# A change to a kernel

A Trainium2 kernel in raw Bass. Each change is traced through the code before it is run; then its result is given, and at the end why.

## The inputs

From the reference program:

~~~python
kernel_name = 'mk_xattn_seq_d2_seqx_r4_1b2e32'
~~~

The reference program's inputs, by name, type and shape:

~~~text
x: float32 [16, 128, 512]
ctx_2048: float32 [16, 128, 512]
mask_BxS2_ik0: int32 [16, 128]
mask_Bx1xSxS2_ff0: float32 [16, 1, 128, 128]
L0_xattn_q_w: float32 [512, 512]
L0_xattn_q_b: float32 [512]
L0_xattn_kv_w: float32 [512, 1024]
L0_xattn_kv_b: float32 [1024]
L0_xattn_out_w: float32 [512, 512]
L0_xattn_out_b: float32 [512]
L0_xattn_postnorm_w: float32 [512]
L0_xattn_mlp_w1: float32 [512, 2048]
L0_xattn_mlp_b1: float32 [2048]
L0_xattn_mlp_w2: float32 [2048, 512]
L0_xattn_mlp_b2: float32 [512]
L1_xattn_Wq: float32 [512, 512]
L1_xattn_bq: float32 [512]
L1_xattn_Wk: float32 [512, 128]
L1_xattn_bk: float32 [128]
L1_xattn_Wv: float32 [512, 128]
L1_xattn_bv: float32 [128]
L1_xattn_Wo: float32 [512, 512]
L1_xattn_bo: float32 [512]
L1_xattn_gamma: float32 [512]
L1_xattn_beta: float32 [512]
~~~

## The kernel

This version passes the check below. Parts that the changes do not touch are left out, as marked.

~~~python
from contextlib import ExitStack
import concourse.bass as bass
from concourse import mybir
F32 = mybir.dt.float32
F32R = mybir.dt.float32r
I32 = mybir.dt.int32
ALU = mybir.AluOpType
ACT = mybir.ActivationFunctionType
AX = mybir.AxisListType
B, R, H = 16, 128, 512
P = 128
KC = H // P
# ... lines 13 to 20 left out
SB = 4
RC = 2
ROUNDS = KC // RC
HALVES = ("hi", "lo")
PASSES = ((0, 0), (0, 1), (1, 0))
class Walk:
    def __init__(self, per_step):
        self.per_step, self.n, self.it, self.steps = per_step, dict.fromkeys(per_step, 0), None, 0
    def enter(self, it, steps):
        self.it, self.steps, self.entered = it, steps, dict(self.n)
# ... lines 31 to 36 left out
    def so_far(self, name, slots=1, slot=0):
        before = (self.n[name] - slot + slots - 1) // slots
        if self.it is not None:
            assert self.per_step[name] * self.steps % slots == 0
            before = before + self.it * (self.per_step[name] * self.steps // slots)
        return before
    def use(self, name, slots=1):
        slot = self.n[name] % slots
        before = self.so_far(name, slots, slot)
        self.n[name] += 1
        return slot, before
    def event(self, name):
        return self.use(name)[1] + 1
def by_chunk(weight):
    return weight.rearrange("(k p) n -> p k n", p=P)
class Staging:
# ... lines 53 to 75 left out
    def take_hi(self, nc, act, u, targets):
        act.wait_ge(self.loaded[u % self.SLOTS], self.loads(u))
        for view, (hi, _) in targets:
            nc.scalar.activation(hi, view(self.view(u)), ACT.Copy).then_inc(self.hi, 1)
# ... lines 80 to 86 left out
def split_product(nc, out, stationary, moving, chunks, first=True, last=True):
    for k in range(chunks):
        for a, b in PASSES:
            mm = nc.tensor.matmul(out, stationary(a, k), moving(b, k),
                                  start=first and k == 0 and (a, b) == PASSES[0],
                                  stop=last and k == chunks - 1 and (a, b) == PASSES[-1])
    return mm
def xattn_kernel(nc, x, ctx_rows, key_mask, add_mask, q_w0, q_b0, kv_w0, kv_b0, out_w0, out_b0, post_w0,
                 w1, b1, w2, b2, Wq, bq, Wk, bk, Wv, bv, Wo, bo, gamma, beta, out):
    with ExitStack() as top:
        ident = top.enter_context(nc.sbuf_tensor("ident", [P, P], F32))
        between = top.enter_context(nc.sbuf_tensor("between", [P, KC, B * R], F32))
        S = [top.enter_context(nc.psum_tensor(f"S{j}", [P, 512], F32)) for j in range(SB)]
        J = [top.enter_context(nc.psum_tensor(f"J{j}", [P, 512], F32)) for j in range(2)]
        O = top.enter_context(nc.psum_tensor("O", [P, 512], F32))
        T = top.enter_context(nc.psum_tensor("T", [P, 512], F32))
        banks = (S, J, O, T)
        every = slice(0, P)
        half = [slice(2 * u, 2 * u + 2) for u in range(FC // 2)]
# ... lines 106 to 115 left out
        part2 += [(2 * KW1, [(every, slice(0, KW1), by_chunk(Wk)), (every, slice(KW1, 2 * KW1), by_chunk(Wv))], 1)]
        part2 += [(H, [(slice(DH1 * g, DH1 * (g + 1)), None, o_rows[g][:, half[u]]) for g in range(KV1)], 1)
                  for u in range(2)]
        staging = Staging(nc, top, [part0, part1, part2])
        attention(nc, top, staging, 0, ident, between, banks, x, ctx_rows, key_mask, q_b0,
                  (kv_b0,), out_b0, post_w0, None, None)
        mlp(nc, top, staging, between, S, J, x, b1, b2)
        attention(nc, top, staging, 1, ident, between, banks, x, ctx_rows, add_mask, bq,
                  (bk, bv), bo, gamma, beta, out)
def attention(nc, top, staging, L, ident, between, banks, x, ctx_rows, mask, q_b, kv_b, o_b,
              norm_w, norm_b, out):
    S, J, O, T = banks
    st = ExitStack()
    def sb(name, shape, dt=F32):
        return st.enter_context(nc.sbuf_tensor(f"{name}_{L}", shape, dt))
    def sem(name):
        return top.enter_context(nc.semaphore(f"{name}_{L}"))
    keys = 2 * R if L == 0 else R
    per_bank = 512 // keys
    scale = 1.0 / DH0 if L == 0 else float(DH1) ** -0.5
    KW = H if L == 0 else KV1 * DH1
    with st:
# ... lines 138 to 155 left out
        hT = [sb(f"hT{h}", [P, KC, 2, R], F32R) for h in HALVES]
        Qn = sb("Qn", [P, H])
        QT = [sb(f"QT{i}", [P, KC, R]) for i in range(2)]
        if L == 0:
            KT = [sb(f"KT{i}", [P, KC, keys]) for i in range(2)]
            V = [sb(f"V{i}", [P, 2, H]) for i in range(2)]
            mrow = [sb(f"mrow{i}", [P, R], I32) for i in range(2)]
            madd = [sb(f"madd{i}", [P, keys]) for i in range(2)]
        else:
            Kn = sb("Kn", [P, KW])
            KT = [sb(f"KT{i}", [P, 2, R]) for i in range(2)]
            V = [sb(f"V{i}", [P, SB, 2, 32]) for i in range(2)]
            madd = [sb(f"madd{i}", [P, R]) for i in range(2)]
        pr = [sb(f"pr{i}", [P, SB, 512]) for i in range(2)]
        nmax = [sb(f"nmax{i}", [P, SB * per_bank]) for i in range(2)]
        den = [sb(f"den{i}", [P, SB * per_bank]) for i in range(2)]
        rec = [sb(f"rec{i}", [P, SB * per_bank]) for i in range(2)]
        pT = sb("pT", [P, SB, 512])
        aT = [[sb(f"aT{i}{h}", [P, KC, R], F32R) for h in HALVES] for i in range(1 + L)]
# ... lines 175 to 181 left out
        consts_loaded, zeroed, prepared = map(sem, ("consts_loaded", "zeroed", "prepared"))
        rows_loaded = [sem(f"rows_loaded{i}") for i in range(2)]
        mask_loaded = [sem(f"mask_loaded{i}") for i in range(2)]
        stored = [sem(f"stored{i}") for i in range(2)]
        J_full = [sem(f"J_full{i}") for i in range(2)]
        J_taken = [sem(f"J_taken{i}") for i in range(2)]
        S_full = [sem(f"S_full{i}") for i in range(SB)]
        S_taken = [sem(f"S_taken{i}") for i in range(SB)]
        O_full, O_taken, T_full, T_taken = map(sem, ("O_full", "O_taken", "T_full", "T_taken"))
        (resid_ready, madd_ready, hT_hi, max_ready, p_ready, rec_ready, normed, aT_hi, squared,
# ... lines 192 to 199 stand in the diff
        PREPARED = 1 if L == 0 else 2
        u0 = staging.first[2 * L]
        targets = {}
        for u in range(2):
            ks = slice(2 * u, 2 * u + 2)
            targets[u0 + u] = [(whole, [w_[:, ks, :] for w_ in wq])]
            targets[staging.first[2 * L + 1] - 2 + u] = [(whole, [w_[:, ks, :] for w_ in wo])]
        if L == 0:
            def take(n):
# ... lines 209 to 214 left out
        WEIGHTS = dict(query=range(u0, u0 + 2), key=range(u0 + 2, end - 2), out=range(end - 2, end))
        def prologue(do):
            do["residual"](0, 0)
            do["turn"](0, 0, 0)
            do["turn"](0, 0, 1)
            do["weights"](WEIGHTS["query"])
            do["query"](0, 0)
            do["weights"](WEIGHTS["key"])
            do["key"](0, 0, 0)
            do["turn_query"](0, 0)
# ... lines 225 to 305 stand in the diff
        def all_entries(eng, w, do):
            prologue(do)
            entry(do, 0, 0, behind=False)
            with eng.Fori(0, (B - 4) // 2) as it:
                w.enter(it, 2)
                entry(do, it * 2 + 1, 1)
                entry(do, it * 2 + 2, 0)
                w.leave((B - 4) // 2)
# ... lines 314 to 319 stand in the diff
        with nc.Block() as block:
            @block.sync
            def _(sp):
                def load_rows(b, s):
                    sp.dma_start(rows[s][:, 0, :], ctx_rows[b]).then_inc(rows_loaded[s], 16)
                    if L == 0:
                        sp.dma_start(rows[s][:, 1, :], x[b]).then_inc(rows_loaded[s], 16)
                    else:
                        for a in range(2):
                            sp.dma_start(rows[s][:, 1, a * 256:(a + 1) * 256],
                                         between[:, 2 * s + a, bass.ds((b - s) * R, 256)])\
                                .then_inc(rows_loaded[s], 16)
                def load_mask(b, s):
                    if L == 0:
                        sp.dma_start(mrow[s][:, :], mask[b].partition_broadcast(P)).then_inc(mask_loaded[s], 16)
                    else:
                        sp.dma_start(madd[s][:, :], mask[b, 0]).then_inc(mask_loaded[s], 16)
                def load_next(b, s):
# ... lines 338 to 345 left out
                    else:
                        sp.wait_ge(max_ready, (b + 1) * (SB * ROUNDS))
# ... lines 348 to 364 left out
                with sp.Fori(0, (B - 4) // 2) as it:
# ... lines 366 to 368 left out
                for b in range(B - 4, B):
# ... lines 370 to 373 left out
                else:
                    for s in range(2):
                        sp.wait_ge(stored[s], 16 * (B // 2 + 1))
            @block.gpsimd
            def _(pool):
# ... lines 379 to 386 left out
                if L == 0:
                    pool.dma_start(bk_part[:, :, :], kv_b[0].rearrange("(c p two) -> p c two", p=P, two=2))\
                        .then_inc(consts_loaded, 16)
                    pool.memset(ident[:, :], 0.0).then_inc(zeroed, 1)
                    for s in range(2):
                        pool.memset(madd[s][:, R:2 * R], 0.0).then_inc(zeroed, 1)
                    pool.wait_ge(zeroed, 3)
                    pool.affine_select(out=ident[:, :], in_=ident[:, :], compare_op=ALU.not_equal,
                                       fill=1.0, base=0, pattern=[[-1, P]], channel_multiplier=1)\
                        .then_inc(prepared, 1)
                else:
                    for s in range(2):
                        pool.memset(V[s][:, :, :, :], 0.0).then_inc(prepared, 1)
                pool.wait_ge(consts_loaded, CONSTS)
# ... lines 401 to 410 stand in the diff
                                           ALU.mult).then_inc(normed, 1)
                def residual(b, s):
                    _, n = w.use("entry", 2)
                    if not isinstance(b, int) or b >= 2:
                        pool.wait_ge(nrm_ready, b - 1)
                    pool.wait_ge(rows_loaded[s], (n + 1) * (16 * ROW_LOADS))
                    pool.tensor_tensor(resid[s][:, :], rows[s][:, 1, :], bo_all[:, :], ALU.add)\
                        .then_inc(resid_ready, 1)
                def norm(b, s):
                    if L == 1:
                        _, n = w.use("done", 2)
                        pool.wait_ge(nrm_ready, b + 1)
                        pool.wait_ge(stored[s], (n + 1) * 16)
                        pool.tensor_tensor(fin[s][:, :], nrm[:, :], nw_all[:, :], ALU.mult).then_inc(scaled, 1)
                        pool.wait_ge(scaled, b + 2)
                        pool.tensor_tensor(fin[s][:, :], fin[s][:, :], nb_all[:, :], ALU.add)\
                            .then_inc(fin_ready, 1)
                def other(*_):
                    pass
# ... lines 430 to 436 stand in the diff
                act.wait_ge(consts_loaded, CONSTS)
                def weights(us):
                    for u in us:
                        staging.take_hi(nc, act, u, targets[u])
                def turn(b, s, kind):
                    _, n = w.use("T")
                    act.wait_ge(T_full, n + 1)
                    nc.scalar.activation(hT[0][:, :, kind, :], T[:, :].rearrange("p (k r) -> p k r", k=KC),
                                         ACT.Copy).then_inc(hT_hi, 1)
                def query(b, s):
                    w.use("J")
                def key(b, s, c):
                    j, n = w.use("J", 2)
                    if L == 0:
                        act.wait_ge(J_full[j], n + 1)
                        nc.scalar.activation(KT[s][:, c, :], J[j][:, 0:keys], ACT.Identity,
                                             bias=bk_part[:, c, 0:1]).then_inc(J_taken[j], 1)
                def value(b, s, kind):
                    w.use("J")
                def turn_query(b, s):
                    _, n = w.use("T")
                    act.wait_ge(T_full, n + 1)
# ... lines 459 to 471 stand in the diff
                    slot = r % 2
                    act.wait_ge(max_ready, w.event("exp"))
                    for h in range(per_bank):
                        part = pr[slot][:, j, h * keys:(h + 1) * keys]
                        at = slice(j * per_bank + h, j * per_bank + h + 1)
                        last = nc.scalar.activation(part, part, ACT.Exp, bias=nmax[slot][:, at],
                                                    accum_out=den[slot][:, at])
                    last.then_inc(p_ready, 1)
                def probs(b, s, r):
                    _, n = w.use("S")
                    for j in range(1, SB, 2):
                        act.wait_ge(S_full[j], n + 1)
                        nc.scalar.activation(pT[:, j, :], S[j][:, :], ACT.Copy).then_inc(S_taken[j], 1)
                def output(b, s):
                    j, n = w.use("J", 2)
                    if L == 0:
                        act.wait_ge(J_taken[j], n + 1)
                        nc.scalar.activation(squares[:, :], res[:, :], ACT.Square, accum_out=stat[:, 0:1])\
                            .then_inc(squared, 1)
                def finish(b, s):
                    if L == 0:
                        _, n = w.use("T")
                        act.wait_ge(T_full, n + 1)
                        nc.scalar.activation(between[:, :, bass.ds(b * R, R)],
                                             T[:, :].rearrange("p (k r) -> p k r", k=KC),
                                             ACT.Copy).then_inc(T_taken, 1)
                def other(*_):
                    pass
# ... lines 500 to 506 stand in the diff
                if L == 1:
                    halves = ident[:, :].rearrange("p (m a d) -> p a m d", a=2, d=DH1)
                    for a in range(2):
                        last = nc.vector.tensor_reduce(parity[:, a:a + 1], halves[:, a], AX.XY, ALU.add)
                        last.then_inc(zeroed, 1)
                dve.wait_ge(consts_loaded, CONSTS)
                dve.wait_ge(prepared, PREPARED)
                def weights(us):
                    for u in us:
                        staging.take_lo(nc, dve, u, targets[u])
                def turn(b, s, kind):
                    if L == 0 and kind == 0:
                        _, n = w.use("entry", 2)
                        dve.wait_ge(mask_loaded[s], (n + 1) * 16)
                        nc.vector.tensor_scalar(madd[s][:, 0:R], mrow[s][:, :], 0.0, NEG, ALU.is_equal,
                                                ALU.mult).then_inc(madd_ready, 1)
                    _, n = w.use("T")
                    dve.wait_ge(T_full, n + 1)
                    dve.wait_ge(hT_hi, w.event("hT"))
                    nc.vector.tensor_tensor(hT[1][:, :, kind, :], T[:, :].rearrange("p (k r) -> p k r", k=KC),
                                            hT[0][:, :, kind, :].bitcast(F32), ALU.subtract)\
                        .then_inc(T_taken, 1)
                def query(b, s):
                    j, n = w.use("J", 2)
                    dve.wait_ge(J_full[j], n + 1)
                    if L == 0:
                        nc.vector.tensor_tensor(Qn[:, :], J[j][:, :], bq_all[:, :], ALU.add)\
                            .then_inc(J_taken[j], 1)
                    else:
                        def by_group(t):
                            return t[:, :].rearrange("p (g c d) -> p g c d", c=GROUPS1, d=DH1)
                        nc.vector.tensor_tensor(Qn[:, :].rearrange("p (c g d) -> p g c d", c=GROUPS1, d=DH1),
                                                by_group(J[j]), by_group(bq_all), ALU.add)\
                            .then_inc(J_taken[j], 1)
                def key(b, s, c):
                    j, n = w.use("J", 2)
                    if L == 1:
                        dve.wait_ge(J_full[j], n + 1)
                        nc.vector.tensor_tensor(Kn[:, :], J[j][:, 0:KW], bkv_all[:, 0:KW], ALU.add)
                        for a in range(2):
                            def heads(t):
                                return t[:, KW:2 * KW].rearrange("p (m a d) -> p a m d", a=2, d=DH1)[:, a]
                            last = nc.vector.tensor_tensor(V[s][:, :, a, a * DH1:(a + 1) * DH1],
                                                           heads(J[j]), heads(bkv_all), ALU.add)
                        last.then_inc(J_taken[j], 1)
                def value(b, s, kind):
                    j, n = w.use("J", 2)
                    dve.wait_ge(J_full[j], n + 1)
                    nc.vector.tensor_tensor(V[s][:, kind, :], J[j][:, :],
                                            bkv_all[:, :].rearrange("p (f two) -> p f two", two=2)[:, :, 1],
                                            ALU.add).then_inc(J_taken[j], 1)
# ... lines 558 to 568 stand in the diff
                            _, m = w.use("entry", 2)
# ... lines 570 to 591 stand in the diff
                        dve.wait_ge(S_full[j], n + 1)
                        nc.vector.tensor_copy(pT[:, j, :], S[j][:, :]).then_inc(S_taken[j], 1)
                def values(b, s, r):
                    hi, lo = (t[:, RC * r:RC * (r + 1), :] for t in aT[s if L else 0])
                    result = O[:, 0:RC * R].rearrange("p (c r) -> p c r", c=RC)
                    _, n = w.use("O")
                    dve.wait_ge(O_full, n + 1)
# ... lines 599 to 606 stand in the diff
                        .then_inc(J_taken[j], 1)
                def inverse_root():
                    m, y, t, h = (stat[:, c:c + 1] for c in (1, 2, 3, 10))
                    nc.vector.tensor_scalar(h, m, -0.5, None, ALU.mult)
                    nc.vector.tensor_scalar(t.bitcast(I32), m.bitcast(I32), 1, None, ALU.logical_shift_right)\
                        .then_inc(small, 1)
                    dve.wait_ge(small, w.event("small"))
                    nc.vector.tensor_scalar(y.bitcast(I32), t.bitcast(I32), -1.0, float(0x5F3759DF), ALU.mult,
                                            ALU.add).then_inc(small, 1)
                    dve.wait_ge(small, w.event("small"))
                    for _ in range(NEWTON):
                        nc.vector.scalar_tensor_tensor(t, y, h, y, ALU.mult, ALU.mult).then_inc(small, 1)
                        dve.wait_ge(small, w.event("small"))
                        nc.vector.scalar_tensor_tensor(y, t, 1.5, y, ALU.add, ALU.mult).then_inc(small, 1)
                        dve.wait_ge(small, w.event("small"))
                def norm(b, s):
                    done = w.event("normed")
                    if L == 0:
                        dve.wait_ge(squared, done)
                        nc.vector.tensor_scalar(stat[:, 1:2], stat[:, 0:1], 1.0 / H, EPS, ALU.mult, ALU.add)\
                            .then_inc(small, 1)
                        dve.wait_ge(small, w.event("small"))
                        inverse_root()
# ... lines 630 to 637 stand in the diff
                            stat[:, c:c + 1] for c in (5, 6, 8, 9, 11, 12))
                        nc.vector.tensor_tensor(stat[:, 0:1], mean_e, mean_o, ALU.add)
                        nc.vector.scalar_tensor_tensor(var, var_e, H * EPS, var_o, ALU.add, ALU.add)
                        nc.vector.tensor_tensor(gap, mean_e, mean_o, ALU.subtract).then_inc(small, 1)
                        dve.wait_ge(small, w.event("small"))
                        nc.vector.tensor_scalar(stat[:, 0:1], stat[:, 0:1], 0.5, None, ALU.mult)
                        nc.vector.scalar_tensor_tensor(stat[:, 13:14], gap, 0.25, gap, ALU.mult, ALU.mult)\
                            .then_inc(small, 1)
                        dve.wait_ge(small, w.event("small"))
                        nc.vector.scalar_tensor_tensor(stat[:, 1:2], var, 1.0 / H, stat[:, 13:14], ALU.mult,
                                                       ALU.add).then_inc(small, 1)
                        dve.wait_ge(small, w.event("small"))
                        inverse_root()
                        dve.wait_ge(scaled, done)
                        nc.vector.tensor_scalar(nrm[:, :], res[:, :], stat[:, 0:1], stat[:, 2:3],
                                                ALU.subtract, ALU.mult).then_inc(nrm_ready, 1)
                def finish(b, s):
                    if L == 0:
                        w.use("T")
                def other(*_):
                    pass
# ... lines 659 to 665 stand in the diff
                pe.wait_ge(prepared, PREPARED)
                def weights(us):
                    pe.wait_ge(staging.split, staging.splits(us[-1] + 1))
                def turn(b, s, kind):
                    if kind == 0:
                        _, e = w.use("entry", 2)
                        pe.wait_ge(rows_loaded[s], (e + 1) * (16 * ROW_LOADS))
                    _, n = w.use("T")
                    pe.wait_ge(T_taken, n)
                    for k in range(KC):
# ... lines 676 to 689 stand in the diff
                                           lambda h, k: hT[h][:, k, :, :], KC)
                    else:
                        mm = split_product(nc, J[j][:, 0:2 * KW], lambda h, k: hT[h][:, k, 0, :],
                                           lambda h, k: wkv[h][:, k, :], KC)
                    mm.then_inc(J_full[j], 1)
                def value(b, s, kind):
                    j, n = w.use("J", 2)
                    pe.wait_ge(J_taken[j], n)
# ... lines 698 to 719 stand in the diff
                            if c == 0:
                                pe.wait_ge(S_taken[j], n)
                            strip = slice(32 * j, 32 * (j + 1))
                            k_ap = KT[s][strip, RC * r + c, :] if L == 0 else KT[s][strip, :, :]
                            mm = nc.tensor.matmul(S[j][:, c * 256:(c + 1) * 256], QT[s][strip, RC * r + c, :],
                                                  k_ap, start=True, stop=True)
                            if c == RC - 1:
                                mm.then_inc(S_full[j], 1)
                def probs(b, s, r):
                    slot = r % 2
                    _, n = w.use("S")
                    for j in range(SB):
                        pe.wait_ge(normed, w.event("bank"))
                        pe.wait_ge(S_taken[j], n)
                        for q in range(4):
                            to = q if L == 0 else (q % 2) * 2 + q // 2
                            mm = nc.tensor.transpose(S[j][:, to * P:(to + 1) * P],
                                                     pr[slot][:, j, q * P:(q + 1) * P], ident[:, :])
                        mm.then_inc(S_full[j], 1)
                def values(b, s, r):
                    _, n = w.use("O")
                    pe.wait_ge(O_taken, n)
                    for j in range(SB):
                        pe.wait_ge(S_taken[j], w.so_far("S"))
                    if L == 0:
                        for c in range(RC):
                            for kind in range(2):
                                for j in range(SB):
                                    head = 4 * (RC * r + c) + j
                                    at = (c * 2 + kind) * R
                                    mm = nc.tensor.matmul(O[32 * j:32 * (j + 1), c * R:(c + 1) * R],
                                                          V[s][:, kind, head * DH0:(head + 1) * DH0],
                                                          pT[:, j, at:at + R], start=kind == 0, stop=kind == 1)
                    else:
                        for a in range(2):
                            for j in range(SB):
                                mm = nc.tensor.matmul(O[32 * j:32 * (j + 1), 0:RC * R], V[s][:, j, a, :],
                                                      pT[:, j, a * RC * R:(a + 1) * RC * R],
                                                      start=a == 0, stop=a == 1)
                    mm.then_inc(O_full, 1)
                def output(b, s):
                    pe.wait_ge(O_taken, w.event("done") * ROUNDS)
                    j, n = w.use("J", 2)
                    pe.wait_ge(J_taken[j], n)
                    split_product(nc, J[j][:, :], lambda h, k: aT[s if L else 0][h][:, k, :], lambda h, k: wo[h][:, k, :], KC)\
                        .then_inc(J_full[j], 1)
                def finish(b, s):
                    if L == 0:
                        _, n = w.use("T")
                        pe.wait_ge(T_taken, n)
                        pe.wait_ge(nrm_ready, w.so_far("done"))
                        for k in range(KC):
                            mm = nc.tensor.transpose(T[:, k * R:(k + 1) * R], nrm[:, k * P:(k + 1) * P], ident[:, :])
                        mm.then_inc(T_full, 1)
                def other(*_):
                    pass
# ... lines 776 to 782 stand in the diff
    RING = 4
    st = ExitStack()
    def sb(name, shape, dt=F32):
        return st.enter_context(nc.sbuf_tensor(f"{name}_m", shape, dt))
    def sem(name):
        return top.enter_context(nc.semaphore(f"{name}_m"))
    with st:
        up = [sb(f"up{h}", [P, KC, FF], F32R) for h in HALVES]
        down = [sb(f"down{h}", [P, FC, H], F32R) for h in HALVES]
# ... lines 792 to 798 left out
        J_full = [sem(f"J_full{i}") for i in range(2)]
        J_taken = [sem(f"J_taken{i}") for i in range(2)]
# ... lines 801 to 805 left out
        PER_PAIR = dict(J=FC, g=FC, pair=1, n=1)
# ... lines 807 to 812 left out
        def all_pairs(eng, w, prepare, pair):
            prepare(0, 0)
            pair(0, 0, True, True)
            with eng.Fori(0, (PAIRS - 2) // 2) as it:
                w.enter(it, 2)
                pair(it * 2 + 1, 1, True, False)
                pair(it * 2 + 2, 0, True, False)
                w.leave((PAIRS - 2) // 2)
            pair(PAIRS - 1, 1, False, False)
        with nc.Block() as block:
# ... lines 823 to 840 left out
            def _(pool):
                pool.dma_start(b2_all[:, :], b2.partition_broadcast(P)).then_inc(consts_loaded, 16)
                with nc.allow_non_contiguous_dma(reason="2048 bias values, one per partition and chunk"):
# ... lines 844 to 852 left out
            def _(act):
                w = Walk(PER_PAIR)
                act.wait_ge(consts_loaded, 32)
                def prepare(i, t):
                    nc.scalar.activation(nT[t][0][:, :, :], between[:, :, bass.ds(i * PR, PR)], ACT.Copy)\
                        .then_inc(n_hi, 1)
                def pair(i, t, ahead, first):
# ... lines 860 to 862 left out
                    for f in range(FC):
                        if first and f + EARLY < 2 * (FC // 2):
                            staging.take_hi(nc, act, u0 + f + EARLY, targets[u0 + f + EARLY])
                        j, n = w.use("J", 2)
                        slot = f % RING
                        act.wait_ge(J_full[j], n + 1)
                        nc.scalar.activation(g[slot][:, :], J[j][:, 0:PR], ACT.Gelu_apprx_tanh,
                                             bias=b1_part[:, f, :]).then_inc(J_taken[j], 1)
                        act.wait_ge(J_taken[j], n + 1)
                        nc.scalar.activation(gs[slot][0][:, :], g[slot][:, :], ACT.Copy).then_inc(g_hi, 1)
                        if ahead and f == FC // 2:
                            prepare(i + 1, 1 - t)
                all_pairs(act, w, prepare, pair)
            @block.vector
            def _(dve):
                w = Walk(PER_PAIR)
                for bank in range(SB):
                    dve.nop().then_inc(A_taken[bank], 1)
                def prepare(i, t):
                    dve.wait_ge(n_hi, w.event("n"))
                    nc.vector.tensor_tensor(nT[t][1][:, :, :], between[:, :, bass.ds(i * PR, PR)],
                                            nT[t][0][:, :, :].bitcast(F32), ALU.subtract).then_inc(n_split, 1)
                def pair(i, t, ahead, first):
# ... lines 886 to 888 left out
                    for f in range(FC):
                        if first and f + EARLY < 2 * (FC // 2):
                            staging.take_lo(nc, dve, u0 + f + EARLY, targets[u0 + f + EARLY])
                        slot = f % RING
                        dve.wait_ge(g_hi, w.event("g"))
                        nc.vector.tensor_tensor(gs[slot][1][:, :], g[slot][:, :], gs[slot][0][:, :].bitcast(F32),
                                                ALU.subtract).then_inc(g_split, 1)
                        if ahead and f == FC // 2:
                            prepare(i + 1, 1 - t)
                    _, n = w.use("pair", 2)
                    for r in range(2):
                        bank = 2 * t + r
                        dve.wait_ge(resid_ready[r], i + 1)
                        dve.wait_ge(A_full[bank], n + 1)
                        nc.vector.tensor_tensor(between[:, 2 * r:2 * r + 2, bass.ds(i * PR, PR)],
                                                S[bank][:, :].rearrange("p (a c) -> p a c", a=2),
                                                resid[r][:, :].rearrange("p (a c) -> p a c", a=2), ALU.add)\
                            .then_inc(A_taken[bank], 1)
                all_pairs(dve, w, prepare, pair)
            @block.tensor
            def _(pe):
# ... lines 910 to 912 left out
                def pair(i, t, ahead, first):
                    _, m = w.use("pair", 2)
                    pe.wait_ge(n_split, i + 1)
                    def up_product(f):
                        j, n = w.use("J", 2)
                        pe.wait_ge(J_taken[j], n)
                        if first:
                            pe.wait_ge(staging.split, staging.splits(u0 + 2 * (f // 2) + 1))
                        split_product(nc, J[j][:, 0:PR], lambda h, k: up[h][:, k, f * P:(f + 1) * P],
                                      lambda h, k: nT[t][h][:, k, :], KC).then_inc(J_full[j], 1)
                    for f in range(LAG):
                        up_product(f)
                    for f in range(FC):
                        if f + LAG < FC:
                            up_product(f + LAG)
                        pe.wait_ge(g_split, w.event("g"))
                        if first:
                            pe.wait_ge(staging.split, staging.splits(u0 + 2 * (f // 2) + 2))
                        for r in range(2):
                            bank = 2 * t + r
                            if f == 0:
                                pe.wait_ge(A_taken[bank], m + 1)
                            mm = split_product(nc, S[bank][:, :],
                                               lambda h, k: gs[f % RING][h][:, r * R:(r + 1) * R],
                                               lambda h, k: down[h][:, f, :], 1, f == 0, f == FC - 1)
                            if f == FC - 1:
                                mm.then_inc(A_full[bank], 1)
                all_pairs(pe, w, prepare, pair)
# ... lines 941 to 945 left out
_OUTS = [((B, R, H), "float32")]
def kernel(**inputs):
# ... lines 948 to 953 left out
    for name in _INS:
        a = _np.ascontiguousarray(inputs[name])
        arrays[f"in_{name}"] = a
        args.append(nc.dram_tensor(f"in_{name}", a.shape, _mybir.dt.from_np(a.dtype), kind="ExternalInput").ap())
    for i, (shape, dtype) in enumerate(_OUTS):
        dt = _mybir.dt.from_np(_np.dtype(dtype))
        args.append(nc.dram_tensor(f"out_{i}", shape, dt, kind="ExternalOutput").ap())
# ... lines 961 to 963 left out
~~~

## The check

Each version is built for the chip and then run in the instruction-level simulator with its race detector on. The run must end, and the outputs must be finite and agree with the reference within bounds. A version can fail by a data race, a semaphore race, a deadlock, NaN or inf, wrong values, a read of memory that it has not written, or a refusal by the build. The simulator fills memory that was never written with NaN and refuses most reads of bytes that still belong to an earlier tile.

## Change 1, to the kernel above

~~~diff
--- before.py
+++ after.py
@@ -192,8 +192,8 @@
          small, nrm_ready, scaled, fin_ready) = map(
             sem, ("resid_ready", "madd_ready", "hT_hi", "max_ready", "p_ready", "rec_ready", "normed",
                   "aT_hi", "squared", "small", "nrm_ready", "scaled", "fin_ready"))
-        PER_STEP = dict(J=8 if L == 0 else 3, S=2 * ROUNDS, O=ROUNDS, T=2 + 1 + 1, entry=1, hT=2,
-                        round=ROUNDS, exp=SB * ROUNDS, bank=SB * ROUNDS, aT=ROUNDS, done=1, normed=1,
+        PER_STEP = dict(J=8 if L == 0 else 4, S=2 * ROUNDS, O=ROUNDS, T=2 + 1 + (1 - L), entry=1, hT=2,
+                        pair=2 * ROUNDS, exp=SB * ROUNDS, bank=SB * ROUNDS, aT=ROUNDS, done=1, normed=1,
                         small=(1 if L == 0 else 4) + 2 + 2 * NEWTON)
         ROW_LOADS = 2 if L == 0 else 3
         CONSTS = 16 * (5 if L == 0 else 6)
@@ -225,81 +225,84 @@
             if L == 0:
                 for c in range(1, KC):
                     do["key"](0, 0, c)
+            else:
+                do["turn_key"](0, 0)
+            do["projected"](0, 0)
+            do["scores"](0, 0, 0)
+            if L == 0:
                 for kind in range(2):
                     do["value"](0, 0, kind)
-            else:
-                do["turn_key"](0, 0)
-            do["scores"](0, 0, 0)
+            for pair in range(2):
+                do["mask"](0, 0, 0, pair)
             do["weights"](WEIGHTS["out"])
-            for j in range(SB):
-                do["exp"](0, 0, 0, j)
             for kind in range(2):
                 do["turn"](1, 1, kind)
             do["residual"](1, 1)
         def first_round(do, b, s, ahead, behind):
             o = 1 - s
-            do["normalise"](b, s, 0)
+            if behind:
+                do["probs"](b - 1, o, 1)
+            do["exp"](b, s, 0, 0)
+            if ahead:
+                do["query"](b + 1, o)
+            do["exp"](b, s, 0, 1)
             do["scores"](b, s, 1)
-            if L == 0:
-                if behind:
-                    do["output"](b - 1, o)
-                if ahead:
-                    do["query"](b + 1, o)
-            do["probs"](b, s, 0)
-            do["exp"](b, s, 1, 0)
-            if L == 1 and ahead:
-                do["query"](b + 1, o)
+            do["mask"](b, s, 1, 0)
+            do["normalise"](b, s, 0, 0)
+            if L == 1 and behind:
+                do["values"](b - 1, o, 1)
+            do["exp"](b, s, 0, 2)
             if ahead:
                 do["key"](b + 1, o, 0)
-            if L == 0 and behind:
-                do["norm"](b - 1, o)
-                if ahead:
-                    do["residual"](b + 1, o)
-            do["exp"](b, s, 1, 1)
-            if ahead:
                 do["turn_query"](b + 1, o)
                 if L == 0:
                     do["key"](b + 1, o, 1)
-            do["exp"](b, s, 1, 2)
-            if L == 0 and behind:
-                do["finish"](b - 1, o)
+            do["exp"](b, s, 0, 3)
+            do["mask"](b, s, 1, 1)
             if ahead:
                 if L == 0:
                     do["key"](b + 1, o, 2)
                 else:
                     do["turn_key"](b + 1, o)
-            do["exp"](b, s, 1, 3)
+            do["normalise"](b, s, 0, 1)
+            if L == 0 and behind:
+                do["values"](b - 1, o, 1)
             if L == 0 and ahead:
                 do["key"](b + 1, o, 3)
-            do["values"](b, s, 0)
         def second_round(do, b, s, ahead, turned, behind):
             o = 1 - s
-            do["normalise"](b, s, 1)
+            do["probs"](b, s, 0)
+            do["exp"](b, s, 1, 0)
+            if ahead:
+                do["projected"](b + 1, o)
+            if behind:
+                do["output"](b - 1, o)
+            do["exp"](b, s, 1, 1)
             if ahead:
                 do["scores"](b + 1, o, 0)
-                if L == 0:
-                    do["value"](b + 1, o, 0)
-            if L == 1 and behind:
-                do["output"](b - 1, o)
-            do["probs"](b, s, 1)
+                do["mask"](b + 1, o, 0, 0)
+            do["normalise"](b, s, 1, 0)
+            do["exp"](b, s, 1, 2)
+            if L == 0 and ahead:
+                do["value"](b + 1, o, 0)
+            if L == 1 and turned:
+                do["turn"](b + 2, s, 0)
+            do["exp"](b, s, 1, 3)
             if ahead:
-                do["exp"](b + 1, o, 0, 0)
-                if L == 0:
-                    do["value"](b + 1, o, 1)
-                do["exp"](b + 1, o, 0, 1)
-            if turned:
-                do["turn"](b + 2, s, 0)
-            if ahead:
-                do["exp"](b + 1, o, 0, 2)
-            if L == 1 and behind:
+                do["mask"](b + 1, o, 0, 1)
+            do["normalise"](b, s, 1, 1)
+            if behind:
                 do["norm"](b - 1, o)
                 if ahead:
                     do["residual"](b + 1, o)
-            do["values"](b, s, 1)
-            if ahead:
-                do["exp"](b + 1, o, 0, 3)
+            if L == 0 and ahead:
+                do["value"](b + 1, o, 1)
+            do["values"](b, s, 0)
+            if behind:
+                do["finish"](b - 1, o)
             if turned:
-                do["turn"](b + 2, s, 1)
+                for kind in range(L, 2):
+                    do["turn"](b + 2, s, kind)
         def entry(do, b, s, ahead=True, turned=True, behind=True):
             first_round(do, b, s, ahead, behind)
             second_round(do, b, s, ahead, turned, behind)
@@ -314,6 +317,8 @@
             entry(do, B - 3, 1)
             entry(do, B - 2, 0, turned=False)
             entry(do, B - 1, 1, ahead=False, turned=False)
+            do["probs"](B - 1, 1, 1)
+            do["values"](B - 1, 1, 1)
             do["output"](B - 1, 1)
             do["norm"](B - 1, 1)
             do["finish"](B - 1, 1)
@@ -401,10 +406,10 @@
                 w = Walk(PER_STEP)
                 if L == 1:
                     pool.nop().then_inc(scaled, 1)
-                def normalise(b, s, r):
+                def normalise(b, s, r, pair):
                     slot = r % 2
-                    pool.wait_ge(rec_ready, w.event("round"))
-                    for j in range(SB):
+                    pool.wait_ge(rec_ready, w.event("pair"))
+                    for j in (2 * pair, 2 * pair + 1):
                         part = pr[slot][:, j, :].rearrange("p (h k) -> p h k", k=keys)
                         by = rec[slot][:, j * per_bank:(j + 1) * per_bank]
                         pool.tensor_tensor(part, part, by.unsqueeze(2).broadcast_to([P, per_bank, keys]),
@@ -430,7 +435,8 @@
                 all_entries(pool, w, dict(normalise=normalise, residual=residual, norm=norm, turn=other,
                                           weights=other, query=other, key=other, turn_query=other,
                                           turn_key=other, value=other, scores=other, exp=other, probs=other,
-                                          values=other, output=other, finish=other))
+                                          values=other, output=other, finish=other, mask=other,
+                                          projected=other))
             @block.scalar
             def _(act):
                 w = Walk(PER_STEP)
@@ -459,13 +465,13 @@
                     nc.scalar.activation(QT[s][:, :, :], T[:, :].rearrange("p (k r) -> p k r", k=KC),
                                          ACT.Copy).then_inc(T_taken, 1)
                 def turn_key(b, s):
-                    _, n = w.use("T")
+                    j, n = w.use("J", 2)
                     act.wait_ge(zeroed, 2)
-                    act.wait_ge(T_full, n + 1)
+                    act.wait_ge(J_full[j], n + 1)
                     for a in range(2):
-                        last = nc.scalar.activation(KT[s][:, a, :], T[:, 0:R], ACT.Copy,
+                        last = nc.scalar.activation(KT[s][:, a, :], J[j][:, 0:R], ACT.Copy,
                                                     scale=parity[:, a:a + 1])
-                    last.then_inc(T_taken, 1)
+                    last.then_inc(J_taken[j], 1)
                 def scores(b, s, r):
                     w.use("S")
                 def exp(b, s, r, j):
@@ -500,7 +506,7 @@
                 all_entries(act, w, dict(weights=weights, turn=turn, query=query, key=key, value=value,
                                          turn_query=turn_query, turn_key=turn_key, scores=scores, exp=exp,
                                          probs=probs, output=output, finish=finish, normalise=other,
-                                         values=other, norm=other, residual=other))
+                                         values=other, norm=other, residual=other, mask=other, projected=other))
             @block.vector
             def _(dve):
                 w = Walk(PER_STEP)
@@ -558,11 +564,13 @@
                 def turn_query(b, s):
                     w.use("T")
                 def turn_key(b, s):
-                    w.use("T")
+                    w.use("J")
+                scored = {}
                 def scores(b, s, r):
-                    slot, _ = w.use("round", 2)
-                    _, n = w.use("S")
-                    if r == 0:
+                    _, scored[r] = w.use("S")
+                def mask(b, s, r, pair):
+                    slot, n = r % 2, scored[r]
+                    if r == 0 and pair == 0:
                         if L == 0:
                             dve.wait_ge(madd_ready, b + 1)
                         else:
@@ -570,22 +578,23 @@
                             dve.wait_ge(mask_loaded[s], (m + 1) * 16)
                     def part(j):
                         return pr[slot][:, j, :].rearrange("p (h k) -> p h k", k=keys)
-                    for j in range(SB):
+                    for j in (2 * pair, 2 * pair + 1):
                         dve.wait_ge(S_full[j], n + 1)
                         nc.vector.scalar_tensor_tensor(
                             part(j), S[j][:, :].rearrange("p (h k) -> p h k", k=keys), scale,
                             madd[s][:, :].unsqueeze(1).broadcast_to([P, per_bank, keys]),
                             ALU.mult, ALU.add).then_inc(S_taken[j], 1)
-                    for j in range(SB):
+                    for j in (2 * pair, 2 * pair + 1):
                         dve.wait_ge(S_taken[j], n + 1)
                         nc.vector.tensor_reduce(nmax[slot][:, j * per_bank:(j + 1) * per_bank], part(j),
                                                 AX.X, ALU.max, negate=True).then_inc(max_ready, 1)
-                def normalise(b, s, r):
+                def normalise(b, s, r, pair):
                     slot = r % 2
-                    for j in range(SB):
+                    sums = slice(pair * 2 * per_bank, (pair + 1) * 2 * per_bank)
+                    for j in range(2):
                         last = w.event("bank")
                     dve.wait_ge(p_ready, last)
-                    nc.vector.reciprocal(rec[slot][:, :], den[slot][:, :]).then_inc(rec_ready, 1)
+                    nc.vector.reciprocal(rec[slot][:, sums], den[slot][:, sums]).then_inc(rec_ready, 1)
                 def probs(b, s, r):
                     _, n = w.use("S")
                     for j in range(0, SB, 2):
@@ -599,8 +608,10 @@
                     nc.vector.tensor_copy(hi, result).then_inc(aT_hi, 1)
                     dve.wait_ge(aT_hi, w.event("aT"))
                     nc.vector.tensor_tensor(lo, result, hi.bitcast(F32), ALU.subtract).then_inc(O_taken, 1)
+                added = []
                 def output(b, s):
                     j, n = w.use("J", 2)
+                    added[:] = [(J_taken[j], n + 1)]
                     dve.wait_ge(resid_ready, b + 1)
                     dve.wait_ge(J_full[j], n + 1)
                     nc.vector.tensor_tensor(res[:, :], J[j][:, :], resid[s][:, :], ALU.add)\
@@ -630,8 +641,7 @@
                         nc.vector.scalar_tensor_tensor(nrm[:, :], res[:, :], stat[:, 2:3], nw_all[:, :],
                                                        ALU.mult, ALU.mult).then_inc(nrm_ready, 1)
                     else:
-                        for j in range(2):
-                            dve.wait_ge(J_taken[j], w.so_far("J", 2, j))
+                        dve.wait_ge(*added[0])
                         nc.vector.bn_stats(stat[:, 4:10], res[:, :]).then_inc(small, 1)
                         dve.wait_ge(small, w.event("small"))
                         mean_e, var_e, mean_o, var_o, gap, var = (
@@ -659,7 +669,8 @@
                 all_entries(dve, w, dict(weights=weights, turn=turn, query=query, key=key, value=value,
                                          turn_query=turn_query, turn_key=turn_key, scores=scores,
                                          normalise=normalise, probs=probs, values=values, output=output,
-                                         norm=norm, finish=finish, exp=other, residual=other))
+                                         norm=norm, finish=finish, exp=other, residual=other, mask=mask,
+                                         projected=other))
             @block.tensor
             def _(pe):
                 w = Walk(PER_STEP)
@@ -676,14 +687,17 @@
                         mm = nc.tensor.transpose(T[:, k * R:(k + 1) * R], rows[s][:, kind, k * P:(k + 1) * P],
                                                  ident[:, :])
                     mm.then_inc(T_full, 1)
+                natural = {}
                 def query(b, s):
                     pe.wait_ge(T_taken, w.so_far("T"))
                     j, n = w.use("J", 2)
+                    natural["query"] = (J_taken[j], n + 1)
                     pe.wait_ge(J_taken[j], n)
                     split_product(nc, J[j][:, :], lambda h, k: hT[h][:, k, 1, :], lambda h, k: wq[h][:, k, :], KC)\
                         .then_inc(J_full[j], 1)
                 def key(b, s, c):
                     j, n = w.use("J", 2)
+                    natural["key"] = (J_taken[j], n + 1)
                     pe.wait_ge(J_taken[j], n)
                     if L == 0:
                         mm = split_product(nc, J[j][:, 0:keys], lambda h, k: wk[h][:, k, c * P:(c + 1) * P],
@@ -698,22 +712,22 @@
                     split_product(nc, J[j][:, :], lambda h, k: hT[h][:, k, kind, :],
                                   lambda h, k: wv[h][:, k, :], KC).then_inc(J_full[j], 1)
                 def turn_query(b, s):
-                    for i in range(2):
-                        pe.wait_ge(J_taken[i], w.so_far("J", 2, i))
+                    pe.wait_ge(*natural["query"])
                     _, n = w.use("T")
                     pe.wait_ge(T_taken, n)
                     for c in range(KC):
                         mm = nc.tensor.transpose(T[:, c * R:(c + 1) * R], Qn[:, c * P:(c + 1) * P], ident[:, :])
                     mm.then_inc(T_full, 1)
                 def turn_key(b, s):
-                    _, n = w.use("T")
-                    pe.wait_ge(T_taken, n)
-                    nc.tensor.transpose(T[:, 0:R], Kn[:, :], ident[:, :]).then_inc(T_full, 1)
-                def scores(b, s, r):
+                    pe.wait_ge(*natural["key"])
+                    j, n = w.use("J", 2)
+                    pe.wait_ge(J_taken[j], n)
+                    nc.tensor.transpose(J[j][:, 0:R], Kn[:, :], ident[:, :]).then_inc(J_full[j], 1)
+                def projected(b, s):
                     for i in range(2):
                         pe.wait_ge(J_taken[i], w.so_far("J", 2, i))
-                    if r == 0:
-                        pe.wait_ge(T_taken, w.so_far("T"))
+                    pe.wait_ge(T_taken, w.so_far("T"))
+                def scores(b, s, r):
                     _, n = w.use("S")
                     for c in range(RC):
                         for j in range(SB):
@@ -776,7 +790,8 @@
                 all_entries(pe, w, dict(weights=weights, turn=turn, query=query, key=key, value=value,
                                         turn_query=turn_query, turn_key=turn_key, scores=scores,
                                         probs=probs, values=values, output=output, finish=finish,
-                                        normalise=other, exp=other, norm=other, residual=other))
+                                        normalise=other, exp=other, norm=other, residual=other,
+                                        mask=other, projected=projected))
 def mlp(nc, top, staging, between, S, J, x, b1, b2):
     PAIRS, PR = B // 2, 2 * R
     LAG = 2
~~~

### Trace

**1. Hunks, in order.**
- `PER_STEP`: for L=1, J goes 3 to 4 and T goes 4 to 3; `round` becomes `pair=4`.
- Schedule: `mask` is split from `scores`, and `projected` is added. `probs(b-1,1)` and `values(b-1,1)` move into the next entry. At L=0, `output`, `norm`, `finish` and `residual` move to the second round.
- `all_entries`: a tail `probs` and `values` for B-1.
- Pool `normalise`: two banks per call, touching `rec_ready`, `normed`, `pr`.
- Scalar `turn_key`: reads a J bank instead of T.
- Vector `turn_key`, `scores`, `mask`, `normalise`: touch S banks, `S_taken`, `max_ready`, `nmax`, `den`, `rec`.
- Vector `output`/`norm`: wait on the recorded `added[0]`.
- Tensor `query`/`key`/`turn_query`/`turn_key`: recorded waits in `natural`; the key transpose goes into J.
- Tensor `projected`: takes over the waits on `J_taken` and `T_taken` from `scores`.
- Handler dictionaries: gain `mask` and `projected`.

**2. Counts.** L=0 uses J for query 1, key 4, value 2, output 1, which is 8. L=1 uses query, key, turn_key, output, which is 4. T at L=0 is two turns, turn_query and finish, 4; at L=1 it is 3. S is two scores plus two probs, 4. `pair` has four `normalise` calls per entry on Pool; `bank` advances 2 per Vector `normalise`, 8 per entry. For two entries every J total is even. All agree.

**3. Names recorded in Python.** Can `scored`, `natural` or `added` go stale across the loop edge? `scored[1]` is set by `scores(b,s,1)` and used by both masks of the same first round. `scored[0]` is set by `scores(b+1,o,0)` and used within the same second round. `query`/`turn_query` and `key`/`turn_key` lie within one first round, `output`/`norm` within one second round. Each value is set before use in the same trip, so `it` is correct.

**4. `pr`, `nmax`, `den`, `rec` at L=0.** Does `mask(b,s,1,0)` overwrite `pr[1]` while `probs(b-1,o,1)` reads it? It waits `dve.wait_ge(S_full[j], n + 1)` for `scores(b,s,1)`, which Tensor issues after those transposes; the Trainium skill's tensor engine page states that matmuls complete in program order. `mask(b+1,o,0,0)` is covered likewise by `scores(b+1,o,0)` behind `probs(b,s,0)`. `nmax[0]` is rewritten only after `normalise(b,s,0,1)` waited `p_ready` for all four exps. `rec[0]` is rewritten after scores that follow `pe.wait_ge(normed, w.event("bank"))`. These close.

**5. `aT` and V at L=0.** There is one `aT` pair. `values(b-1,o,1)` fills chunks 2 and 3, `output(b-1,o)` reads all, and `values(b,s,0)` refills chunks 0 and 1. On Vector, `output` waits `J_full[j]` before that refill, so the readers have finished. `value(b+1,o,·)` writes V[o] after a `J_full` that follows `values(b-1,o,1)` on Tensor.

**6. Waits of the moved `values`, L=0.** The unchanged Tensor line is `pe.wait_ge(S_taken[j], w.so_far("S"))` for all four j. `so_far` with one slot returns every S use so far, including a just-issued `scores`, not only the last `probs`. In first round b, S runs `probs(b-1,1)`, then `scores(b,1)`, so the wait also covers the masks of `scores(b,1)`.
At L=0 Vector's order is `mask(b,s,1,0)`, `normalise(b,s,0,0)`, `mask(b,s,1,1)`, `normalise(b,s,0,1)`, `values(b-1,o,1)`. Both masks come before Vector's `values`, so all four banks are taken. In the second round, `mask(b+1,o,0,0)` and `mask(b+1,o,0,1)` both precede `values(b,s,0)`. L=0 closes.

**7. The same wait at L=1.** Is there an equal order? The branch `if L == 1 and behind: do["values"](b - 1, o, 1)` stands after `normalise(b,s,0,0)` and before `do["mask"](b, s, 1, 1)`.
First case, b=1, the first loop trip. S uses:
- `scores(0,0)` 1, `scores(0,1)` 2, `probs(0,0)` 3, `scores(1,0)` 4 through entry 0;
- `probs(0,1)` 5, `scores(1,1)` 6 in entry 1.

Tensor reaches `values(0,0,1)` with `so_far("S")` = 6 and waits `S_taken[0..3]` >= 6.
- Banks 0 and 1 reach 6 by `mask(1,1,1,0)`, whose loop is `for j in (2 * pair, 2 * pair + 1)`.
- Banks 2 and 3 have 5: two masks, `probs(0,0)`, `mask(1,1,0,1)`, `probs(0,1)`. The sixth is only in `mask(1,1,1,1)`.

Vector's queue after `mask(1,1,1,0)` is `normalise(1,1,0,0)`, then `values(0,0,1)`, which begins `dve.wait_ge(O_full, n + 1)`. Before that batch `O_full` is 1, from `values(0,0,0)`; here n is 1, so the wait needs 2. The second increment is `mm.then_inc(O_full, 1)` at the end of Tensor's blocked `values(0,0,1)`. Vector cannot pass on to `mask(1,1,1,1)`.

**8. Can anything else break the cycle?** The printed increments of `S_taken` are Vector's `mask` and `probs` (even banks) and Scalar's `probs` (odd banks). Scalar's next `probs`, `probs(1,1,0)`, waits a later `S_full` from Tensor, which is blocked. A hidden extra increment of `S_taken` would also defeat Vector's own `dve.wait_ge(S_taken[j], n + 1)` before its reduce, so a preset count does not fit the printed lines. `O_full` is incremented only by Tensor's `values`. The cycle stands: Tensor waits for Vector's mask of banks 2 and 3, and Vector waits for Tensor's `O_full`.

**9. Remaining places.** The new `turn_key` reads J at 128 fp32 columns, which fits one bank; Scalar may read PSUM, and `J_taken[j]` is incremented once after two copies. The Kn write has no increment of its own, but the later V add increments `J_taken`, which `natural["key"]` waits for. `projected` precedes `scores(b+1,o,0)` and covers KT and QT. `residual(b+1,o)` waits `nrm_ready` >= b, which `norm(b-1)` supplies just before. No earlier fault appears.

**10. Weighing.** L=0 and the MLP show no fault in the printed lines. In the second attention block at b=1, Tensor and Vector block each other on every schedule. The forecast is a hang, met before any wrong output can be compared.

Verdict before the run: it deadlocks (chance of passing: 3 in 100).

### Result

The version deadlocked.

~~~text
DeadlockException: Deadlock detected!
simulate(): machine quiescent with 17 timeline(s) still parked — deadlock:
  core 0 I-5279: parked on SemWait { wait: SyncWait { sync_type: semaphore, id: 192, ant_name: Some("max_ready_1"), wait_mode: sem_ge_imm, wait_value: Some(16), wait_reg: None }, receive_overhead_ns: 0 }
  core 0 I-5430: parked on SemWait { wait: SyncWait { sync_type: semaphore, id: 194, ant_name: Some("rec_ready_1"), wait_mode: sem_ge_reg, wait_value: None, wait_reg: Some("Pool_tmp_5427") }, receive_overhead_ns: 35 }
  core 0 I-5680: parked on SemWait { wait: SyncWait { sync_type: semaphore, id: 187, ant_name: Some("T_full_1"), wait_mode: sem_ge_reg, wait_value: None, wait_reg: Some("Activation_tmp_5677") }, receive_overhead_ns: 8 }
  core 0 I-6140: parked on SemWait { wait: SyncWait { sync_type: semaphore, id: 185, ant_name: Some("O_full_1"), wait_mode: sem_ge_reg, wait_value: None, wait_reg: Some("DVE_tmp_6137") }, receive_overhead_ns: 7 }
[cut]
~~~

## Trying a fix

Step 7 found this fault: the parked `O_full_1` wait is Vector's `values`; the `max_ready_1` wait for 16 lacks `mask(1,1,1,1)`. The message is cut before Tensor's `S_taken` wait. Tensor's `values` must await only the copies of its own `probs`, preserving the new schedule.

~~~diff
--- before.py
+++ after.py
@@ -743,4 +743,5 @@
                     slot = r % 2
                     _, n = w.use("S")
+                    natural["probs"] = n + 1
                     for j in range(SB):
                         pe.wait_ge(normed, w.event("bank"))
@@ -755,5 +756,5 @@
                     pe.wait_ge(O_taken, n)
                     for j in range(SB):
-                        pe.wait_ge(S_taken[j], w.so_far("S"))
+                        pe.wait_ge(S_taken[j], natural["probs"])
                     if L == 0:
                         for c in range(RC):
~~~

At b=1 Tensor now waits for 5, which the copies of `probs(0,0,1)` supply. Later mask increments follow `scores`, which waited for those copies, so the smaller count stays unambiguous. Each `probs` and its `values` share a trip, so the recorded expression is current. The risk is a second L=1 fault hidden by the hang, perhaps in left-out loading lines; the printed queues show no other cycle, so passing is likely. Chance of passing: 87 in 100.

The patched version passed the check.

The run confirms that the kernel now ends with agreeing outputs and no reported race; the patched version was not run on a chip. The patch cures the fault: `values` waits for the copies that fill `pT`, and no mask of a later `scores`. It only lowers a count, so it adds no order and takes back no part of the change, and the printed lines show no other place to mend. Both hunks form one repair, tested together.

## Why change 1 failed

The rule comes from the code: a wait must not need an increment that can only follow a signal which the waiting engine gives after that wait.

In the kernel before the change the same count was safe: `probs` was the last S use before `values`, and Vector's `scores` had emptied all four banks earlier in its queue. A chip would hang too: the Trainium skill's PSUM page calls VectorE's queue strict FIFO, and matmuls start in program order.

The trace in hindsight. Step 7 decided it, and its counts hold. The parked `rec_ready_1` and `T_full_1` waits fit Pool at `normalise(1,1,0,1)` and Scalar at `turn_query` for the next entry. Step 8 partly rested on left-out lines when it excluded preset increments of `S_taken`; the deadlock, and the passing patch that changes this wait alone, settle that doubt. Steps 6 and 9 cleared the first block and the remaining places, and the patched version, which passes, bears that out for the check.

To carry over. When a handler is split or moved past another, recount each wait built on a total of uses: the total may now include a use whose increment can come only after a signal that the waiting engine gives after that wait.
